# A change to a kernel

A Trainium2 kernel in raw Bass. Each change is traced through the code before it is run; then its result is given, and at the end why.

## The inputs

From the reference program:

~~~python
kernel_name = 'mk_adj_preln_d2_adj_r2_2f3a7f'
~~~

The reference program's inputs, by name, type and shape:

~~~text
x: float32 [4096, 128]
adj: float32 [4096, 4096]
L0_gnn_weight: float32 [128, 128]
L0_gnn_bias: float32 [128]
L1_gnn_weight: float32 [256, 128]
L1_gnn_bias: float32 [128]
~~~

## The kernel

This version passes the check below. Parts that the changes do not touch are left out, as marked.

~~~python
from contextlib import ExitStack
import numpy as np
import concourse.bass as bass
from concourse import mybir
F32 = mybir.dt.float32
F32R = mybir.dt.float32r
I32 = mybir.dt.int32
ACT = mybir.ActivationFunctionType
ALU = mybir.AluOpType
AX_X = mybir.AxisListType.X
P = 128
N = 4096
D = 128
TILES = N // P
BLOCK = 1024
BLOCKS = N // BLOCK
BT = BLOCK // P
PAIRS = TILES // 2
BANK = 512
HALVES = BLOCK // BANK
HALF = BT // 2
UNIT = 2 * BLOCK
SLOTS = 8
HI_BUFS, LO_BUFS = 4, 4
LAYER_UNITS = BLOCKS * PAIRS
PLAIN = 4
assert PLAIN % HI_BUFS == 0 and PLAIN % LO_BUFS == 0 and PLAIN <= SLOTS
LN_EPS = 1e-5
MIN_NORM = 1e-15
BALL = float(np.float32(1.0 - 1e-5))
ATANH_CLIP = float(np.float32(1.0 - 1e-7))
ATANH_BALL = float(0.5 * (np.log1p(np.float64(np.float32(BALL))) - np.log1p(-np.float64(np.float32(BALL)))))
SERIES_BELOW = 0.2
SERIES = [1.0 / (2 * k + 1) for k in range(1, 6)]
ORDER0 = list(range(PAIRS // 2, PAIRS)) + list(range(PAIRS // 2))
ORDER1 = list(range(PAIRS))
assert SLOTS == PAIRS // 2
W0T, W0, W1_SELF, W1_AGG, EYE, CENTER, CONSTS = range(7)
def two_layers(nc, x, x_t, adj_units, consts, bias0, bias1, out):
    with ExitStack() as ctx:
        def sb(name, shape, dt=F32):
            return ctx.enter_context(nc.sbuf_tensor(name, shape, dt))
        def sem(name):
            return ctx.enter_context(nc.semaphore(name))
# ... lines 45 to 48 left out
        h_rows = sb("h_rows", [P, TILES, D])
# ... lines 50 to 56 left out
        b0_row = sb("b0_row", [P, D])
        b1_row = sb("b1_row", [P, D])
        ones = sb("ones", [P, P])
        b0_sq = sb("b0_sq", [P, 1])
        w0t_v = sb("w0t_v", [P, D + 1])
        bs = sb("bs", [P, 8])
        bn6 = sb("bn6", [P, TILES, 6])
        mv = sb("mv", [P, TILES, 2])
        S = 40
        sc = sb("sc", [P, S, TILES])
        row_sums = sb("row_sums", [P, TILES, 2])
        root_tmp = sb("root_tmp", [P, 3, TILES])
        ps_ = sb("ps_", [P, 16, BT])
        half_b = sb("half_b", [P, 2, BT])
        mhalf_b = sb("mhalf_b", [P, BT])
        psum = ctx.enter_context(nc.psum_tensor("psum", [P, 8, BANK], F32))
        turned = psum[:, 4:6, :].rearrange("p a b -> p (a b)")
# ... lines 74 to 78 left out
        made = sem("made")
        setup_v = sem("setup_v")
# ... lines 81 to 87 left out
        kept = sem("kept")
        reduced = sem("reduced")
        row_v = sem("row_v")
        row_a = sem("row_a")
# ... lines 92 to 104 left out
        last_p = sem("last_p")
        stored = sem("stored")
        ident = cst[:, EYE, :]
        def ring_pair(slot):
            return ring[:, slot, :]
        xt_sb = ring[:, 6:8, :].rearrange("p a b -> p (a b)")
        ut = [ring[:, 5, i * BLOCK:(i + 1) * BLOCK] for i in range(2)]
        ut_sq = [ring[:, 4, i * BLOCK:(i + 1) * BLOCK] for i in range(2)]
        mx_sq = [buf[:, i * HALF:(i + 1) * HALF, :] for buf in (tmp_a, tmp_b) for i in range(2)]
        MX_SQ_BUFS = len(mx_sq)
# ... lines 115 to 119 left out
        def _(sp):
            x_tiles = x.rearrange("(t p) d -> p t d", p=P)
            sp.dma_start(cst[:, :, :], consts).then_inc(const_loaded, 16)
            sp.dma_start(b0_col[:, :], bias0.rearrange("(d a) -> d a", a=1)).then_inc(const_loaded, 16)
            sp.dma_start(b0_row[:, :], bias0.rearrange("(a d) -> a d", a=1).broadcast_to([P, D])).then_inc(const_loaded, 16)
            sp.dma_start(b1_row[:, :], bias1.rearrange("(a d) -> a d", a=1).broadcast_to([P, D])).then_inc(const_loaded, 16)
            for c in range(BLOCKS):
                sp.dma_start(xt_sb[:, c * BLOCK:(c + 1) * BLOCK], x_t[:, c * BLOCK:(c + 1) * BLOCK]).then_inc(xt_loaded[c], 16)
                sp.dma_start(x_rows[:, c * BT:(c + 1) * BT, :], x_tiles[:, c * BT:(c + 1) * BT, :]).then_inc(x_loaded[c], 16)
            def load(slot, unit):
                sp.dma_start(ring_pair(slot), adj_units[unit]).then_inc(slot_loaded[slot], 16)
            for u in range(4):
                load(u, ORDER0[u])
            sp.wait_ge(projected, 2 * BLOCKS)
            for u in range(4, SLOTS):
                load(u, ORDER0[u])
            for u in range(SLOTS, PAIRS):
                if u - SLOTS < PLAIN:
                    sp.wait_ge(unit_done, u - SLOTS + 1)
                else:
                    sp.wait_ge(lo_ready, u - SLOTS + 1 - PLAIN)
                load(u % SLOTS, ORDER0[u])
            with sp.Fori(1, BLOCKS) as b:
                for u in range(PAIRS):
                    sp.wait_ge(lo_ready, b * PAIRS + (u - SLOTS + 1 - PLAIN))
                    load(u % SLOTS, b * PAIRS + ORDER0[u])
            for u in range(SLOTS, PAIRS):
                sp.wait_ge(lo_ready, LAYER_UNITS + u - SLOTS + 1 - PLAIN)
                load(u % SLOTS, (BLOCKS - 1) * PAIRS + u)
            with sp.Fori(1, BLOCKS) as b:
                for u in range(PAIRS):
                    sp.wait_ge(lo_ready, b * PAIRS + (LAYER_UNITS + u - SLOTS + 1 - PLAIN))
                    load(u % SLOTS, b * (-PAIRS) + ((BLOCKS - 1) * PAIRS + u))
        @block.gpsimd
        def _(pool):
            nc.gpsimd.memset(ones[:, :], 1.0).then_inc(made, 1)
            nc.gpsimd.memset(half_b[:, :, :], 0.5).then_inc(made, 1)
            nc.gpsimd.memset(mhalf_b[:, :], -0.5).then_inc(made, 1)
            pool.wait_ge(made, 3)
            pool.wait_ge(setup_v, 3)
            nc.gpsimd.tensor_tensor(bs[:, 1:2], bs[:, 0:1], half_b[:, 0, 0:1], ALU.pow).then_inc(setup_g, 1)
            with pool.Fori(1, BLOCKS + 1) as b:
                pool.wait_ge(post_a, (b - 1) * POST_A + POSTA["sums"])
                nc.gpsimd.tensor_tensor(ps_[:, 2:4, :], ps_[:, 0:2, :], half_b[:, :, :], ALU.pow).then_inc(post_g, 1)
                pool.wait_ge(post_v, (b - 1) * POST_V + POSTV["var"])
                nc.gpsimd.tensor_tensor(ps_[:, 12, :], ps_[:, 11, :], mhalf_b[:, :], ALU.pow).then_inc(post_g, 1)
        @block.tensor
        def _(pe):
            pe.wait_ge(const_loaded, 64)
            pe.wait_ge(made, 3)
            pe.wait_ge(setup_v, 1)
            nc.tensor.matmul(setup_ps[:, 0:1], cst[:, W0, :], b0_col[:, :], start=True, stop=True)
            nc.tensor.matmul(setup_ps[:, 1:2], ones[:, :], b0_sq[:, :], start=True, stop=True).then_inc(setup_p, 1)
            pe.wait_ge(setup_v, 3)
            def center(c):
                pe.wait_ge(xt_loaded[c], 16)
                if c >= 2:
                    pe.wait_ge(relued, c - 1)
                for h in range(HALVES):
                    q = slice(h * BANK, (h + 1) * BANK)
                    mm = nc.tensor.matmul(cen[c % 2][:, q], cst[:, CENTER, :], xt_sb[:, c * BLOCK + h * BANK:c * BLOCK + (h + 1) * BANK],
                                          start=True, stop=True)
                mm.then_inc(centered, 1)
            def project(m):
                c, first = m // 2, m % 2 * HALF
                if m == 0:
                    pe.wait_ge(setup_v, 3)
                if m % 2 == 0:
                    pe.wait_ge(relued, c + 1)
                if m >= 2:
                    pe.wait_ge(kept, 3 * (m - 2) + 2)
                for t in range(first, first + HALF):
                    nc.tensor.matmul(mx_all[:, t, 0:D + 1], ut[c % 2][:, t * P:(t + 1) * P], w0t_v[:, :], start=True, stop=True)
                if m % 2 == 0:
                    pe.wait_ge(squared, c + 1)
                for t in range(first, first + HALF):
                    mm = nc.tensor.matmul(mx_all[:, t, D + 1:D + 2], ut_sq[c % 2][:, t * P:(t + 1) * P], ones[:, 0:1], start=True, stop=True)
# ... lines 197 to 204 left out
            def multiply(n0, b, order, feat_waits, hooks, plain=0):
                acc0 = (b % 2) * HALVES
                for u, k in enumerate(order):
                    if u in hooks:
                        hooks[u]()
                    if u < plain and 2 * k in [first for first, _ in GROUPS]:
                        pe.wait_ge(tangent, [first for first, _ in GROUPS].index(2 * k) + 1)
                    if k in feat_waits:
                        pe.wait_ge(feat_hi_ready, feat_waits[k])
                        pe.wait_ge(feat_lo_ready, feat_waits[k])
                    if u < plain:
                        pe.wait_ge(slot_loaded[u], 16)
                        for e in range(2):
                            for h in range(HALVES):
                                mm = nc.tensor.matmul(psum[:, acc0 + h, :], h_rows[:, 2 * k + e, :],
                                                      ring[:, u, e * BLOCK + h * BANK:e * BLOCK + (h + 1) * BANK],
                                                      start=(u == 0 and e == 0), stop=False)
                        mm.then_inc(unit_done, 1)
                        continue
                    hb, lb = u % HI_BUFS, u % LO_BUFS
                    for part, ready, buf in (("hi", hi_ready, adj_hi[:, hb, :]), ("lo", lo_ready, adj_lo[:, lb, :])):
                        pe.wait_ge(ready, n0 + (u + 1 - PLAIN))
                        for e in range(2):
                            for w in ((feat_hi, feat_lo) if part == "hi" else (feat_hi,)):
                                for h in range(HALVES):
                                    mm = nc.tensor.matmul(psum[:, acc0 + h, :], w[:, 2 * k + e, :],
                                                          buf[:, e * BLOCK + h * BANK:e * BLOCK + (h + 1) * BANK],
                                                          start=(plain == 0 and u == 0 and part == "hi" and e == 0 and w is feat_hi),
                                                          stop=(u == PAIRS - 1 and part == "lo" and e == 1))
                    mm.then_inc(unit_done, 1)
            def turn(src, waits):
                for s, v in waits:
                    pe.wait_ge(s, v)
                for t in range(BT):
                    mm = nc.tensor.transpose(turned[:, t * P:(t + 1) * P], src[:, t, :], ident)
                mm.then_inc(turn_done, 1)
            pe.wait_ge(kept, 3 * 2 * BLOCKS - 1)
            multiply(0, 0, ORDER0, {first // 2: g + 1 for g, (first, _) in enumerate(FEATS[:-1])}, {}, plain=PLAIN)
            pe.wait_ge(feat_hi_ready, len(FEATS))
            pe.wait_ge(feat_lo_ready, len(FEATS))
            with pe.Fori(1, BLOCKS) as b:
                multiply(b * PAIRS, b, ORDER0, {}, {
                    1: lambda: turn(tmp_a, [(acc_read, b)])})
            multiply(LAYER_UNITS, 0, ORDER1, {c * BT // 2: NG + c + 1 for c in range(BLOCKS)}, {
                1: lambda: turn(tmp_a, [(acc_read, BLOCKS)])})
            def last_products(n):
                pe.wait_ge(last_a, 2 * n)
                for t in range(BT):
                    nc.tensor.matmul(prod[:, t * D:(t + 1) * D], tmp_b[:, t, :], cst[:, W1_SELF, :], start=True, stop=False)
                    mm = nc.tensor.matmul(prod[:, t * D:(t + 1) * D], tmp_a[:, t, :], cst[:, W1_AGG, :], start=False, stop=True)
                mm.then_inc(last_p, 1)
# ... lines 256 to 262 left out
        def _(act):
            def split_hi(n, u, slot, loads, first=False):
                if loads is not None:
                    act.wait_ge(slot_loaded[slot], loads * 16)
                if not first:
                    act.wait_ge(unit_done, n - HI_BUFS + 1)
                nc.scalar.activation(adj_hi[:, u % HI_BUFS, :], ring_pair(slot), ACT.Copy).then_inc(hi_ready, 1)
            act.wait_ge(setup_v, 4)
            nc.scalar.activation(bs[:, 3:4], bs[:, 2:3], ACT.Tanh).then_inc(setup_a, 1)
            for c in range(BLOCKS + 1):
                if c < BLOCKS:
# ... lines 274 to 277 left out
                if c:
                    for m in (2 * c - 2, 2 * c - 1):
                        here, tiles = slice(m % 2 * HALF, (m % 2 + 1) * HALF), slice(m * HALF, (m + 1) * HALF)
                        act.wait_ge(projected, m + 1)
                        nc.scalar.activation(h_rows[:, tiles, :], mx_all[:, here, 0:D], ACT.Copy).then_inc(kept, 1)
                        nc.scalar.activation(row_sums[:, tiles, :], mx_all[:, here, D:D + 2], ACT.Copy).then_inc(kept, 1)
                        act.wait_ge(kept, 3 * m + 1)
                        if m >= MX_SQ_BUFS:
                            act.wait_ge(reduced, m - MX_SQ_BUFS + 1)
                        nc.scalar.activation(mx_sq[m % MX_SQ_BUFS], h_rows[:, tiles, :], ACT.Square).then_inc(kept, 1)
            act.wait_ge(row_v, ROW["ln1_in"])
            nc.scalar.activation(sc[:, 9, :], sc[:, 8, :], ACT.Ln).then_inc(row_a, 1)
            act.wait_ge(row_v, ROW["tanh_in"])
            nc.scalar.activation(sc[:, 11, :], sc[:, 10, :], ACT.Tanh).then_inc(row_a, 1)
            for u in range(PLAIN, PLAIN + PRE_SPLIT):
                split_hi(u, u, u, 1, first=True)
            act.wait_ge(row_v, ROW["ln2_in"])
            nc.scalar.activation(sc[:, 13, :], sc[:, 12, :], ACT.Ln).then_inc(row_a, 1)
            def copy_acc(count_before, dst, b):
                act.wait_ge(unit_done, count_before)
                acc = psum[:, ((b - 1) % 2) * HALVES:((b - 1) % 2) * HALVES + HALVES, :] if isinstance(b, int) else \
                    psum[:, bass.ds(((b + 1) % 2) * HALVES, HALVES), :]
                return nc.scalar.activation(dst[:, :, :].rearrange("p t d -> p (t d)"), acc.rearrange("p a b -> p (a b)"), ACT.Copy)
            for u in range(PLAIN + PRE_SPLIT, PAIRS + 1):
                if u in FEAT_AT:
                    f = FEAT_AT[u]
                    rows = slice(*FEATS[f])
                    act.wait_ge(tangent, FEAT_TANGENTS[f])
                    nc.scalar.activation(feat_hi[:, rows, :], h_rows[:, rows, :], ACT.Copy).then_inc(feat_hi_ready, 1)
                if u < PAIRS:
                    split_hi(u, u, u % SLOTS, u // SLOTS + 1, first=(u < PLAIN + HI_BUFS))
            nc.scalar.activation(bs[:, 7:8], bs[:, 2:3], ACT.Tanh).then_inc(setup_a, 1)
            def post(b, step):
                base = (b - 1) * POST_A
# ... lines 312 to 319 left out
                elif step == 2:
                    nc.scalar.activation(tmp_c[:, :, :].rearrange("p t d -> p (t d)"), turned, ACT.Relu).then_inc(post_a, 1)
                elif step == 3:
                    act.wait_ge(post_a, base + 2)
# ... lines 324 to 326 left out
                elif step == 4:
                    act.wait_ge(post_v, (b - 1) * POST_V + POSTV["tanh_in"])
                    nc.scalar.activation(ps_[:, 8, :], ps_[:, 7, :], ACT.Tanh).then_inc(post_a, 1)
                elif step == 5:
                    act.wait_ge(post_v, (b - 1) * POST_V + POSTV["shift"])
# ... lines 332 to 336 left out
            POST_AT = {3: 0, 5: 1, 6: 2, 7: 3, 11: 4}
            def layer0_block(b, finish_before):
                for u in range(PAIRS):
                    if u == 1 and finish_before:
                        post(b - 1, 5)
                    if u in POST_AT:
                        post(b, POST_AT[u])
                    split_hi(b * PAIRS + u, u, u % SLOTS, b * 2 + (u // SLOTS + 1))
# ... lines 345 to 347 left out
            def feat_split(c):
                rows = slice(c * BT, (c + 1) * BT)
                act.wait_ge(post_a, (c + 1) * POST_A)
                act.wait_ge(unit_done, LAYER_UNITS - PAIRS + ORDER0.index((c + 1) * BT // 2 - 1) + 1)
                nc.scalar.activation(feat_hi[:, rows, :], h_rows[:, rows, :], ACT.Copy).then_inc(feat_hi_ready, 1)
            PRE = 2 * BLOCKS
            for u in range(PAIRS):
# ... lines 355 to 361 left out
            def last(b, step):
                if step == 0:
                    copy_acc(b * PAIRS + LAYER_UNITS, tmp_a, b).then_inc(last_a, 1)
                elif step == 1:
                    act.wait_ge(turn_done, b + BLOCKS)
                    nc.scalar.activation(tmp_b[:, :, :].rearrange("p t d -> p (t d)"), turned, ACT.Copy).then_inc(last_a, 1)
                else:
                    act.wait_ge(last_v, (b - 1) * LAST_V + LASTV["y"])
                    act.dma_start(out_blocks[b * -1 + BLOCKS], tmp_c[:, :, :]).then_inc(stored, 16)
            out_blocks = out.rearrange("(g t p) d -> g p t d", p=P, t=BT)
            LAST_AT = {3: 0, 5: 1, 11: 2}
# ... lines 373 to 381 left out
        def _(dve):
            V = nc.vector
            def steps(s, names):
                state = {"n": 0}
                def done(ins, name=None):
                    ins.then_inc(s, 1)
                    state["n"] += 1
                    if name:
                        assert names[name] == state["n"], (name, state["n"])
                    return state["n"]
                return done
            def split_lo(n, u, slot, first=False):
                dve.wait_ge(hi_ready, n + (1 - PLAIN))
                if not first:
                    dve.wait_ge(unit_done, n - LO_BUFS + 1)
                V.tensor_tensor(adj_lo[:, u % LO_BUFS, :], ring_pair(slot), adj_hi[:, u % HI_BUFS, :].bitcast(F32),
                                ALU.subtract).then_inc(lo_ready, 1)
            dve.wait_ge(const_loaded, 64)
            V.tensor_tensor(b0_sq[:, :], b0_col[:, :], b0_col[:, :], ALU.mult).then_inc(setup_v, 1)
            dve.wait_ge(setup_p, 1)
            V.tensor_copy(w0t_v[:, D:D + 1], setup_ps[:, 0:1])
            V.tensor_copy(w0t_v[:, 0:D], cst[:, W0T, :]).then_inc(setup_v, 1)
            V.tensor_copy(bs[:, 0:1], setup_ps[:, 1:2]).then_inc(setup_v, 1)
            dve.wait_ge(setup_g, 1)
            V.tensor_scalar(bs[:, 2:3], bs[:, 1:2], MIN_NORM, None, ALU.max).then_inc(setup_v, 1)
            dve.wait_ge(setup_a, 1)
            V.tensor_scalar(bs[:, 4:5], bs[:, 3:4], BALL, None, ALU.min).then_inc(setup_v, 1)
            dve.wait_ge(setup_v, 5)
            V.reciprocal(bs[:, 5:6], bs[:, 2:3]).then_inc(setup_v, 1)
            V.tensor_tensor(bs[:, 6:7], bs[:, 4:5], bs[:, 4:5], ALU.mult).then_inc(setup_v, 1)
            dve.wait_ge(setup_v, 6)
            V.tensor_tensor(bs[:, 0:1], bs[:, 4:5], bs[:, 5:6], ALU.mult).then_inc(setup_v, 1)
            cb, y2 = bs[:, 0:1], bs[:, 6:7]
            dve.wait_ge(setup_v, 8)
            done = steps(row_v, ROW)
            MB = row_sums[:, :, 0]
            def square_ut(c):
                dve.wait_ge(relued, c + 1)
                if c >= 2:
                    dve.wait_ge(projected, 2 * (c - 1))
                V.tensor_tensor(ut_sq[c % 2], ut[c % 2], ut[c % 2], ALU.mult).then_inc(squared, 1)
            def aggregate(c):
                dve.wait_ge(row_v, ROW[f"bn{c}"])
                for t in range(c * BT, (c + 1) * BT):
                    i = V.bn_aggr(mv[:, t, :], bn6[:, t, :])
                if c == BLOCKS - 1:
                    done(i, "aggr")
                    dve.wait_ge(row_v, ROW["aggr"])
                    done(V.tensor_scalar(sc[:, 0, :], mv[:, :, 1], LN_EPS, None, ALU.add), "var")
            square_ut(0)
            square_ut(1)
            for c in range(BLOCKS):
# ... lines 434 to 440 left out
                for m in (2 * c, 2 * c + 1):
                    dve.wait_ge(kept, 3 * m + 3)
                    V.tensor_reduce(sc[:, 2, m * HALF:(m + 1) * HALF], mx_sq[m % MX_SQ_BUFS], AX_X, ALU.add).then_inc(reduced, 1)
                if c + 2 < BLOCKS:
                    square_ut(c + 2)
                if c < BLOCKS - 1:
                    aggregate(c)
            dve.wait_ge(reduced, 2 * BLOCKS)
            dve.wait_ge(kept, 3 * 2 * BLOCKS)
            done(V.tensor_copy(sc[:, 1, :], row_sums[:, :, 1]), "sums")
            def r(i):
                return sc[:, i, :]
            def need(n):
                dve.wait_ge(row_v, n)
            def artanh(w, ratio, t, ln_name, ln_out, ln_count):
                done(V.tensor_scalar(r(t), r(w), -1.0, 1.0, ALU.mult, ALU.add))
                n = done(V.tensor_tensor(r(t + 3), r(w), r(w), ALU.mult))
                need(n)
                n = done(V.reciprocal(r(t + 1), r(t)))
                need(n)
                done(V.scalar_tensor_tensor(out=r(ratio), in0=r(w), scalar=1.0, in1=r(t + 1), op0=ALU.add, op1=ALU.mult), ln_name)
                n = done(V.tensor_scalar(r(t + 2), r(t + 3), SERIES[-1], None, ALU.mult))
                for co in SERIES[-2::-1]:
                    need(n)
                    n = done(V.scalar_tensor_tensor(out=r(t + 2), in0=r(t + 2), scalar=co, in1=r(t + 3), op0=ALU.add, op1=ALU.mult))
                need(n)
                done(V.tensor_scalar(r(t + 1), r(w), SERIES_BELOW, None, ALU.is_ge))
                n = done(V.scalar_tensor_tensor(out=r(t + 3), in0=r(t + 2), scalar=1.0, in1=r(w), op0=ALU.add, op1=ALU.mult))
                need(n)
                dve.wait_ge(row_a, ln_count)
                n = done(V.scalar_tensor_tensor(out=r(t), in0=r(ln_out), scalar=0.5, in1=r(t + 3), op0=ALU.mult, op1=ALU.subtract))
                need(n)
                n = done(V.tensor_tensor(r(t + 2), r(t), r(t + 1), ALU.mult))
                need(n)
                n = done(V.tensor_tensor(r(t + 4), r(t + 2), r(t + 3), ALU.add))
                need(n)
            def root(v, out_inv, out_root, shape):
                y, a = out_inv, root_tmp[:, 0:shape, :]
                i = done(V.tensor_scalar(a.bitcast(I32), v.bitcast(I32), 1, None, ALU.logical_shift_right))
                need(i)
                i = done(V.tensor_scalar(y.bitcast(I32), a.bitcast(I32), -1, 0x5F3759DF, ALU.mult, ALU.add))
                for _ in range(3):
                    need(i)
                    i = done(V.scalar_tensor_tensor(out=a, in0=y, scalar=-0.5, in1=v, op0=ALU.mult, op1=ALU.mult))
                    need(i)
                    i = done(V.tensor_tensor(a, a, y, ALU.mult))
                    need(i)
                    i = done(V.scalar_tensor_tensor(out=y, in0=a, scalar=1.5, in1=y, op0=ALU.add, op1=ALU.mult))
                need(i)
                if out_root is not None:
                    done(V.tensor_tensor(out_root[0], out_root[1], out_root[2], ALU.mult), out_root[3])
            need(ROW["sums"])
            root(sc[:, 0:3, :], sc[:, 3:6, :], (sc[:, 4:6, :], sc[:, 1:3, :], sc[:, 4:6, :], "roots"), 3)
            need(ROW["roots"])
            RSTD, UN, MN_ = r(3), r(4), r(5)
            done(V.tensor_tensor(r(15), UN, RSTD, ALU.mult))
            n = done(V.tensor_tensor(r(16), MN_, RSTD, ALU.mult))
            need(n)
            done(V.tensor_scalar(r(17), r(15), MIN_NORM, None, ALU.max))
            done(V.tensor_scalar(r(18), r(16), MIN_NORM, None, ALU.max))
            n = done(V.tensor_scalar(r(19), r(15), MIN_NORM, ATANH_CLIP, ALU.max, ALU.min))
            need(n)
            done(V.reciprocal(r(20), r(17)))
            n = done(V.reciprocal(r(21), r(18)))
            need(n)
            done(V.tensor_tensor(r(22), r(18), r(20), ALU.mult))
            artanh(19, 8, 23, "ln1_in", 9, 1)
            done(V.tensor_tensor(r(10), r(22), r(27), ALU.mult), "tanh_in")
            n = done(V.tensor_tensor(r(28), RSTD, r(21), ALU.mult))
            need(n)
            n = done(V.tensor_tensor(r(29), r(28), MB, ALU.mult))
            dve.wait_ge(row_a, 2)
            n = done(V.tensor_scalar(r(30), r(11), BALL, None, ALU.min))
            need(n)
            PN = r(30)
            done(V.tensor_tensor(r(31), PN, PN, ALU.mult))
            done(V.scalar_tensor_tensor(out=r(15), in0=r(29), scalar=cb, in1=PN, op0=ALU.mult, op1=ALU.mult))
            n = done(V.tensor_tensor(r(32), r(28), PN, ALU.mult))
            need(n)
            done(V.tensor_scalar(r(16), r(15), 2.0, 1.0, ALU.mult, ALU.add))
            n = done(V.tensor_scalar(r(17), r(31), -1.0, 1.0, ALU.mult, ALU.add))
            need(n)
            done(V.tensor_scalar(r(18), r(16), y2, None, ALU.add))
            n = done(V.scalar_tensor_tensor(out=r(20), in0=r(31), scalar=y2, in1=r(16), op0=ALU.mult, op1=ALU.add))
            need(n)
            n = done(V.tensor_scalar(r(21), r(20), MIN_NORM, None, ALU.max))
            need(n)
            n = done(V.reciprocal(r(22), r(21)))
            need(n)
            done(V.tensor_tensor(r(33), r(18), r(22), ALU.mult))
            n = done(V.tensor_tensor(r(34), r(17), r(22), ALU.mult))
            need(n)
            done(V.tensor_tensor(r(35), r(33), PN, ALU.mult))
            done(V.tensor_tensor(r(36), r(33), r(34), ALU.mult))
            done(V.tensor_scalar(r(37), r(34), y2, None, ALU.mult))
            n = done(V.tensor_scalar(r(38), r(15), 2.0, None, ALU.mult))
            need(n)
            done(V.tensor_tensor(r(16), r(35), r(35), ALU.mult))
            done(V.tensor_tensor(r(17), r(36), r(38), ALU.mult))
            n = done(V.tensor_tensor(r(18), r(37), r(34), ALU.mult))
            need(n)
            n = done(V.tensor_tensor(r(20), r(16), r(17), ALU.add))
            need(n)
            n = done(V.tensor_tensor(r(21), r(20), r(18), ALU.add))
            need(n)
            done(V.tensor_scalar(r(6), r(21), 0.0, None, ALU.max), "zn2")
            need(ROW["zn2"])
            root(sc[:, 6:7, :], sc[:, 15:16, :], (sc[:, 7, :], sc[:, 6, :], sc[:, 15, :], "zn"), 1)
            need(ROW["zn"])
            done(V.tensor_scalar(r(39), r(7), MIN_NORM, None, ALU.max))
            n = done(V.tensor_scalar(r(19), r(7), MIN_NORM, BALL, ALU.max, ALU.min))
            need(n)
            n = done(V.reciprocal(r(20), r(39)))
            artanh(19, 12, 23, "ln2_in", 13, 3)
            n = done(V.tensor_tensor(r(21), r(27), r(20), ALU.mult))
            need(n)
            done(V.tensor_tensor(r(22), r(21), r(33), ALU.mult))
            n = done(V.tensor_tensor(r(35), r(21), r(34), ALU.mult))
            need(n)
            done(V.tensor_tensor(r(36), r(22), r(32), ALU.mult))
            n = done(V.tensor_scalar(r(37), r(35), cb, None, ALU.mult))
            need(n)
            bias_part = [tmp_a, tmp_b]
            def tangent_of(g):
                rows, n = slice(*GROUPS[g]), GROUPS[g][1] - GROUPS[g][0]
                V.tensor_tensor(bias_part[g % 2][:, 0:n, :], b0_row[:, None, :].broadcast_to([P, n, D]),
                                r(37)[:, rows, None].broadcast_to([P, n, D]), ALU.mult).then_inc(row_v, 1)
                need(ROW_END + g + 1)
                for t in range(n):
                    j = GROUPS[g][0] + t
                    i = V.scalar_tensor_tensor(out=h_rows[:, j, :], in0=h_rows[:, j, :], scalar=sc[:, 36, j:j + 1],
                                               in1=bias_part[g % 2][:, t, :], op0=ALU.mult, op1=ALU.add)
                i.then_inc(tangent, 1)
            def tangent_lo(f):
                rows = slice(*FEATS[f])
                dve.wait_ge(feat_hi_ready, f + 1)
                V.tensor_tensor(feat_lo[:, rows, :], h_rows[:, rows, :], feat_hi[:, rows, :].bitcast(F32),
                                ALU.subtract).then_inc(feat_lo_ready, 1)
            ROW_END = n
            assert ROW_END == ROW["end"], ROW_END
# ... lines 581 to 592 left out
                def did(ins, count):
                    ins.then_inc(post_v, 1)
# ... lines 595 to 605 left out
                    did(V.tensor_scalar(q(7), q(10), MIN_NORM, None, ALU.max), POSTV["tanh_in"])
# ... lines 607 to 628 left out
                    did(V.tensor_scalar(q(11), mv[:, 0:BT, 1], LN_EPS, None, ALU.add), POSTV["var"])
# ... lines 630 to 633 left out
            def before_post(b, step):
                if step in (4, 5):
                    dve.wait_ge(post_v, (b - 1) * POST_V + POSTV[{4: "x", 5: "bn"}[step]])
            POST_AT = {9: 2, 11: 3, 12: 4, 13: 5, 14: 6}
# ... lines 638 to 643 left out
            def feat_split(c):
                rows = slice(c * BT, (c + 1) * BT)
                dve.wait_ge(feat_hi_ready, NG + c + 1)
                V.tensor_tensor(feat_lo[:, rows, :], h_rows[:, rows, :], feat_hi[:, rows, :].bitcast(F32),
                                ALU.subtract).then_inc(feat_lo_ready, 1)
            for u in range(PAIRS):
                split_lo(LAYER_UNITS + u, u, u % SLOTS)
# ... lines 651 to 655 left out
            def last(b, step):
                v0 = (b - 1) * LAST_V
                rows = bass.ds(b * -BT + TILES, BT) if not isinstance(b, int) else slice(TILES - b * BT, TILES - b * BT + BT)
                if step == 0:
                    V.tensor_copy(tmp_c[:, :, :], h_rows[:, rows, :]).then_inc(last_v, 1)
                else:
                    dve.wait_ge(last_p, b)
                    V.tensor_tensor(tmp_c[:, :, :], prod.rearrange("p (t d) -> p t d", d=D),
                                    b1_row[:, None, :].broadcast_to([P, BT, D]), ALU.add).then_inc(last_v, 1)
                    dve.wait_ge(last_v, v0 + 2)
                    V.scalar_tensor_tensor(out=tmp_c[:, :, :].rearrange("p t d -> p (t d)"),
                                           in0=tmp_c[:, :, :].rearrange("p t d -> p (t d)"), scalar=0.0,
                                           in1=x_rows[:, rows, :].rearrange("p t d -> p (t d)"),
                                           op0=ALU.max, op1=ALU.add).then_inc(last_v, 1)
            with dve.Fori(1, BLOCKS) as b:
                for u in range(PAIRS):
# ... lines 672 to 676 left out
                dve.wait_ge(stored, b * 16)
            last(BLOCKS, 0)
            last(BLOCKS, 1)
ROW = {"bn0": 1, "bn1": 2, "bn2": 3, "bn3": 4, "aggr": 5, "var": 6, "sums": 7, "roots": 19, "ln1_in": 31, "tanh_in": 42,
       "zn2": 66, "zn": 78, "ln2_in": 85, "end": 100}
POSTV = {"tanh_in": 6, "x": 10, "bn": 11, "var": 13, "shift": 14}
POSTA = {"sums": 3, "tanh": 4}
POST_V, POST_A = 14, 5
LASTV = {"h": 1, "y": 3}
LAST_V = 3
GROUPS = [(16, 18), (18, 24), (24, 32), (0, 8), (8, 16)]
FEATS = [(24, 32), (0, 8), (8, 16), (16, 24)]
FEAT_TANGENTS = [3, 4, 5, 2]
NG = len(FEATS)
PRE_SPLIT = 2
TANGENT_BEFORE = {4: [2], 7: [3], 9: [4]}
FEAT_LO_BEFORE = {5: [0], 8: [1], 11: [2], 13: [3]}
FEAT_AT = {8: 0, 9: 1, 11: 2, 13: 3}
KEPT_POST_ACT = {3: [0], 5: [1, 2], 6: [3], 8: [4], 11: [5]}
KEPT_FEAT_ACT = {0: [0], 3: [1], 4: [2], 11: [3]}
KEPT_POST_DVE = {7: [2], 8: [3, 4, 5], 9: [6]}
KEPT_FEAT_DVE = {0: [0], 3: [1], 4: [2], 11: [3]}
def kernel(x, adj, L0_gnn_weight, L0_gnn_bias, L1_gnn_weight, L1_gnn_bias):
    import concourse.bacc as bacc
    from concourse.bass_utils import run_bass_kernel_spmd
    x, adj, w0, w1 = (np.ascontiguousarray(a) for a in (x, adj, L0_gnn_weight, L1_gnn_weight))
# ... lines 703 to 712 left out
    args = [nc.dram_tensor(k, a.shape, mybir.dt.from_np(a.dtype), kind="ExternalInput").ap() for k, a in arrays.items()]
    args.append(nc.dram_tensor("out", (N, D), F32, kind="ExternalOutput").ap())
# ... lines 715 to 718 left out
~~~

## The check

Each version is built for the chip and then run in the instruction-level simulator with its race detector on. The run must end, and the outputs must be finite and agree with the reference within bounds. A version can fail by a data race, a semaphore race, a deadlock, NaN or inf, wrong values, a read of memory that it has not written, or a refusal by the build. The simulator fills memory that was never written with NaN and refuses most reads of bytes that still belong to an earlier tile.

## Change 1, to the kernel above

~~~diff
--- before.py
+++ after.py
@@ -30,8 +30,8 @@
 BALL = float(np.float32(1.0 - 1e-5))
 ATANH_CLIP = float(np.float32(1.0 - 1e-7))
 ATANH_BALL = float(0.5 * (np.log1p(np.float64(np.float32(BALL))) - np.log1p(-np.float64(np.float32(BALL)))))
-SERIES_BELOW = 0.2
-SERIES = [1.0 / (2 * k + 1) for k in range(1, 6)]
+SERIES_BELOW = 0.15
+SERIES = [1.0 / (2 * k + 1) for k in range(1, 4)]
 ORDER0 = list(range(PAIRS // 2, PAIRS)) + list(range(PAIRS // 2))
 ORDER1 = list(range(PAIRS))
 assert SLOTS == PAIRS // 2
@@ -59,13 +59,12 @@
         ones = sb("ones", [P, P])
         b0_sq = sb("b0_sq", [P, 1])
         w0t_v = sb("w0t_v", [P, D + 1])
-        bs = sb("bs", [P, 8])
+        bs = sb("bs", [P, 10])
         bn6 = sb("bn6", [P, TILES, 6])
         mv = sb("mv", [P, TILES, 2])
-        S = 40
-        sc = sb("sc", [P, S, TILES])
+        sc = sb("sc", [P, 40, TILES])
         row_sums = sb("row_sums", [P, TILES, 2])
-        root_tmp = sb("root_tmp", [P, 3, TILES])
+        root_tmp = sb("root_tmp", [P, 6, TILES])
         ps_ = sb("ps_", [P, 16, BT])
         half_b = sb("half_b", [P, 2, BT])
         mhalf_b = sb("mhalf_b", [P, BT])
@@ -105,6 +104,11 @@
         last_p = sem("last_p")
         stored = sem("stored")
         ident = cst[:, EYE, :]
+        rstd = sc[:, 3, :]
+        (w1, ratio1, log1, stretched, tanh_arg, tanh_out, unit, xy_p, pn, x2, xy_2, gain, A, B, den, Ax, xB, BB,
+         rden) = (sc[:, 14 + i, :] for i in range(19))
+        alpha, beta, num, over, inv = w1, log1, stretched, tanh_arg, xB
+        zn, w2_, zm, rz, ratio2, log2, shrunk = tanh_out, unit, xy_p, pn, x2, xy_2, gain
         def ring_pair(slot):
             return ring[:, slot, :]
         xt_sb = ring[:, 6:8, :].rearrange("p a b -> p (a b)")
@@ -165,8 +169,12 @@
                 nc.gpsimd.tensor_tensor(ps_[:, 12, :], ps_[:, 11, :], mhalf_b[:, :], ALU.pow).then_inc(post_g, 1)
         @block.tensor
         def _(pe):
+            def warm_up(count):
+                for _ in range(count):
+                    nc.tensor.matmul(turned[:, 0:P], ones[:, :], ones[:, :], start=True, stop=True)
+            pe.wait_ge(made, 3)
+            warm_up(8)
             pe.wait_ge(const_loaded, 64)
-            pe.wait_ge(made, 3)
             pe.wait_ge(setup_v, 1)
             nc.tensor.matmul(setup_ps[:, 0:1], cst[:, W0, :], b0_col[:, :], start=True, stop=True)
             nc.tensor.matmul(setup_ps[:, 1:2], ones[:, :], b0_sq[:, :], start=True, stop=True).then_inc(setup_p, 1)
@@ -238,6 +246,8 @@
                 for t in range(BT):
                     mm = nc.tensor.transpose(turned[:, t * P:(t + 1) * P], src[:, t, :], ident)
                 mm.then_inc(turn_done, 1)
+            pe.wait_ge(row_v, ROW["ln2_in"])
+            warm_up(8)
             pe.wait_ge(kept, 3 * 2 * BLOCKS - 1)
             multiply(0, 0, ORDER0, {first // 2: g + 1 for g, (first, _) in enumerate(FEATS[:-1])}, {}, plain=PLAIN)
             pe.wait_ge(feat_hi_ready, len(FEATS))
@@ -286,13 +296,13 @@
                             act.wait_ge(reduced, m - MX_SQ_BUFS + 1)
                         nc.scalar.activation(mx_sq[m % MX_SQ_BUFS], h_rows[:, tiles, :], ACT.Square).then_inc(kept, 1)
             act.wait_ge(row_v, ROW["ln1_in"])
-            nc.scalar.activation(sc[:, 9, :], sc[:, 8, :], ACT.Ln).then_inc(row_a, 1)
+            nc.scalar.activation(log1, ratio1, ACT.Ln).then_inc(row_a, 1)
             act.wait_ge(row_v, ROW["tanh_in"])
-            nc.scalar.activation(sc[:, 11, :], sc[:, 10, :], ACT.Tanh).then_inc(row_a, 1)
+            nc.scalar.activation(tanh_out, tanh_arg, ACT.Tanh).then_inc(row_a, 1)
             for u in range(PLAIN, PLAIN + PRE_SPLIT):
                 split_hi(u, u, u, 1, first=True)
             act.wait_ge(row_v, ROW["ln2_in"])
-            nc.scalar.activation(sc[:, 13, :], sc[:, 12, :], ACT.Ln).then_inc(row_a, 1)
+            nc.scalar.activation(log2, ratio2, ACT.Ln).then_inc(row_a, 1)
             def copy_acc(count_before, dst, b):
                 act.wait_ge(unit_done, count_before)
                 acc = psum[:, ((b - 1) % 2) * HALVES:((b - 1) % 2) * HALVES + HALVES, :] if isinstance(b, int) else \
@@ -413,8 +423,12 @@
             V.tensor_tensor(bs[:, 0:1], bs[:, 4:5], bs[:, 5:6], ALU.mult).then_inc(setup_v, 1)
             cb, y2 = bs[:, 0:1], bs[:, 6:7]
             dve.wait_ge(setup_v, 8)
+            cb_2, y2_1 = bs[:, 8:9], bs[:, 9:10]
+            V.tensor_scalar(cb_2, cb, 2.0, None, ALU.mult).then_inc(setup_v, 1)
+            V.tensor_scalar(y2_1, y2, 1.0, None, ALU.add).then_inc(setup_v, 1)
+            dve.wait_ge(setup_v, 10)
             done = steps(row_v, ROW)
-            MB = row_sums[:, :, 0]
+            dot_b = row_sums[:, :, 0]
             def square_ut(c):
                 dve.wait_ge(relued, c + 1)
                 if c >= 2:
@@ -448,127 +462,130 @@
             dve.wait_ge(reduced, 2 * BLOCKS)
             dve.wait_ge(kept, 3 * 2 * BLOCKS)
             done(V.tensor_copy(sc[:, 1, :], row_sums[:, :, 1]), "sums")
-            def r(i):
-                return sc[:, i, :]
             def need(n):
                 dve.wait_ge(row_v, n)
-            def artanh(w, ratio, t, ln_name, ln_out, ln_count):
-                done(V.tensor_scalar(r(t), r(w), -1.0, 1.0, ALU.mult, ALU.add))
-                n = done(V.tensor_tensor(r(t + 3), r(w), r(w), ALU.mult))
+            def artanh_times(w, ratio, log, logs, out, tmp, ratio_name, out_name, factor):
+                t, rt, s, w2, wk, wm, hk = (sc[:, tmp + i, :] for i in range(7))
+                i_t = done(V.tensor_scalar(t, w, -1.0, 1.0, ALU.mult, ALU.add))
+                i_w2 = done(V.tensor_tensor(w2, w, w, ALU.mult))
+                i_hk = done(V.tensor_scalar(hk, w, SERIES_BELOW, 0.5, ALU.is_ge, ALU.mult))
+                need(i_t)
+                i_rt = done(V.reciprocal(rt, t))
+                need(i_w2)
+                i_s = done(V.tensor_scalar(s, w2, SERIES[2], None, ALU.mult))
+                need(i_rt)
+                done(V.scalar_tensor_tensor(out=ratio, in0=w, scalar=1.0, in1=rt, op0=ALU.add, op1=ALU.mult), ratio_name)
+                k, i_k = factor()
+                need(i_s)
+                i_s = done(V.scalar_tensor_tensor(out=s, in0=s, scalar=SERIES[1], in1=w2, op0=ALU.add, op1=ALU.mult))
+                need(i_k)
+                i_wk = done(V.tensor_tensor(wk, w, k, ALU.mult))
+                need(i_s)
+                i_s = done(V.scalar_tensor_tensor(out=s, in0=s, scalar=SERIES[0], in1=w2, op0=ALU.add, op1=ALU.mult))
+                need(max(i_wk, i_hk))
+                i_wm = done(V.scalar_tensor_tensor(out=wm, in0=w, scalar=SERIES_BELOW, in1=wk, op0=ALU.is_lt, op1=ALU.mult))
+                i_hk = done(V.tensor_tensor(hk, hk, k, ALU.mult))
+                need(i_wm)
+                i_s = done(V.scalar_tensor_tensor(out=s, in0=s, scalar=1.0, in1=wm, op0=ALU.add, op1=ALU.mult))
+                need(i_hk)
+                dve.wait_ge(row_a, logs)
+                i_l = done(V.tensor_tensor(t, log, hk, ALU.mult))
+                need(i_l)
+                return done(V.tensor_tensor(out, t, s, ALU.add), out_name)
+            def root(v, y, a, b):
+                i = done(V.tensor_scalar(a.bitcast(I32), v.bitcast(I32), 1, None, ALU.logical_shift_right))
+                need(i)
+                i = done(V.tensor_scalar(y.bitcast(I32), a.bitcast(I32), -1, 0x5F3759DF, ALU.mult, ALU.add))
+                need(i)
+                i = done(V.tensor_tensor(a, y, v, ALU.mult))
+                need(i)
+                i = done(V.tensor_tensor(a, a, y, ALU.mult))
+                need(i)
+                i = done(V.tensor_scalar(b, a, 0.375, -1.25, ALU.mult, ALU.add))
+                need(i)
+                i = done(V.tensor_tensor(b, b, a, ALU.mult))
+                need(i)
+                i = done(V.scalar_tensor_tensor(out=y, in0=b, scalar=1.875, in1=y, op0=ALU.add, op1=ALU.mult))
+                need(i)
+                i = done(V.scalar_tensor_tensor(out=a, in0=y, scalar=-0.5, in1=v, op0=ALU.mult, op1=ALU.mult))
+                need(i)
+                i = done(V.tensor_tensor(a, a, y, ALU.mult))
+                need(i)
+                i = done(V.scalar_tensor_tensor(out=y, in0=a, scalar=1.5, in1=y, op0=ALU.add, op1=ALU.mult))
+                need(i)
+            root(sc[:, 0:3, :], sc[:, 3:6, :], root_tmp[:, 0:3, :], root_tmp[:, 3:6, :])
+            n = done(V.tensor_tensor(sc[:, 6:8, :], sc[:, 4:6, :], sc[:, 1:3, :], ALU.mult))
+            need(n)
+            n = done(V.tensor_tensor(sc[:, 8:10, :], sc[:, 6:8, :], rstd[:, None, :].broadcast_to([P, 2, TILES]), ALU.mult))
+            need(n)
+            n = done(V.tensor_scalar(w1, sc[:, 8, :], MIN_NORM, ATANH_CLIP, ALU.max, ALU.min))
+            norms = done(V.tensor_scalar(sc[:, 10:12, :], sc[:, 8:10, :], MIN_NORM, None, ALU.max))
+            need(n)
+            def stretch():
+                need(norms)
+                n = done(V.reciprocal(sc[:, 12:14, :], sc[:, 10:12, :]))
                 need(n)
-                n = done(V.reciprocal(r(t + 1), r(t)))
-                need(n)
-                done(V.scalar_tensor_tensor(out=r(ratio), in0=r(w), scalar=1.0, in1=r(t + 1), op0=ALU.add, op1=ALU.mult), ln_name)
-                n = done(V.tensor_scalar(r(t + 2), r(t + 3), SERIES[-1], None, ALU.mult))
-                for co in SERIES[-2::-1]:
-                    need(n)
-                    n = done(V.scalar_tensor_tensor(out=r(t + 2), in0=r(t + 2), scalar=co, in1=r(t + 3), op0=ALU.add, op1=ALU.mult))
-                need(n)
-                done(V.tensor_scalar(r(t + 1), r(w), SERIES_BELOW, None, ALU.is_ge))
-                n = done(V.scalar_tensor_tensor(out=r(t + 3), in0=r(t + 2), scalar=1.0, in1=r(w), op0=ALU.add, op1=ALU.mult))
-                need(n)
-                dve.wait_ge(row_a, ln_count)
-                n = done(V.scalar_tensor_tensor(out=r(t), in0=r(ln_out), scalar=0.5, in1=r(t + 3), op0=ALU.mult, op1=ALU.subtract))
-                need(n)
-                n = done(V.tensor_tensor(r(t + 2), r(t), r(t + 1), ALU.mult))
-                need(n)
-                n = done(V.tensor_tensor(r(t + 4), r(t + 2), r(t + 3), ALU.add))
-                need(n)
-            def root(v, out_inv, out_root, shape):
-                y, a = out_inv, root_tmp[:, 0:shape, :]
-                i = done(V.tensor_scalar(a.bitcast(I32), v.bitcast(I32), 1, None, ALU.logical_shift_right))
-                need(i)
-                i = done(V.tensor_scalar(y.bitcast(I32), a.bitcast(I32), -1, 0x5F3759DF, ALU.mult, ALU.add))
-                for _ in range(3):
-                    need(i)
-                    i = done(V.scalar_tensor_tensor(out=a, in0=y, scalar=-0.5, in1=v, op0=ALU.mult, op1=ALU.mult))
-                    need(i)
-                    i = done(V.tensor_tensor(a, a, y, ALU.mult))
-                    need(i)
-                    i = done(V.scalar_tensor_tensor(out=y, in0=a, scalar=1.5, in1=y, op0=ALU.add, op1=ALU.mult))
-                need(i)
-                if out_root is not None:
-                    done(V.tensor_tensor(out_root[0], out_root[1], out_root[2], ALU.mult), out_root[3])
-            need(ROW["sums"])
-            root(sc[:, 0:3, :], sc[:, 3:6, :], (sc[:, 4:6, :], sc[:, 1:3, :], sc[:, 4:6, :], "roots"), 3)
-            need(ROW["roots"])
-            RSTD, UN, MN_ = r(3), r(4), r(5)
-            done(V.tensor_tensor(r(15), UN, RSTD, ALU.mult))
-            n = done(V.tensor_tensor(r(16), MN_, RSTD, ALU.mult))
-            need(n)
-            done(V.tensor_scalar(r(17), r(15), MIN_NORM, None, ALU.max))
-            done(V.tensor_scalar(r(18), r(16), MIN_NORM, None, ALU.max))
-            n = done(V.tensor_scalar(r(19), r(15), MIN_NORM, ATANH_CLIP, ALU.max, ALU.min))
-            need(n)
-            done(V.reciprocal(r(20), r(17)))
-            n = done(V.reciprocal(r(21), r(18)))
-            need(n)
-            done(V.tensor_tensor(r(22), r(18), r(20), ALU.mult))
-            artanh(19, 8, 23, "ln1_in", 9, 1)
-            done(V.tensor_tensor(r(10), r(22), r(27), ALU.mult), "tanh_in")
-            n = done(V.tensor_tensor(r(28), RSTD, r(21), ALU.mult))
-            need(n)
-            n = done(V.tensor_tensor(r(29), r(28), MB, ALU.mult))
+                return stretched, done(V.tensor_tensor(stretched, sc[:, 11, :], sc[:, 12, :], ALU.mult))
+            artanh_times(w1, ratio1, log1, 1, tanh_arg, 33, "ln1_in", "tanh_in", stretch)
+            n = done(V.tensor_tensor(unit, rstd, sc[:, 13, :], ALU.mult))
+            need(n)
+            done(V.scalar_tensor_tensor(out=xy_p, in0=unit, scalar=cb_2, in1=dot_b, op0=ALU.mult, op1=ALU.mult))
             dve.wait_ge(row_a, 2)
-            n = done(V.tensor_scalar(r(30), r(11), BALL, None, ALU.min))
-            need(n)
-            PN = r(30)
-            done(V.tensor_tensor(r(31), PN, PN, ALU.mult))
-            done(V.scalar_tensor_tensor(out=r(15), in0=r(29), scalar=cb, in1=PN, op0=ALU.mult, op1=ALU.mult))
-            n = done(V.tensor_tensor(r(32), r(28), PN, ALU.mult))
-            need(n)
-            done(V.tensor_scalar(r(16), r(15), 2.0, 1.0, ALU.mult, ALU.add))
-            n = done(V.tensor_scalar(r(17), r(31), -1.0, 1.0, ALU.mult, ALU.add))
-            need(n)
-            done(V.tensor_scalar(r(18), r(16), y2, None, ALU.add))
-            n = done(V.scalar_tensor_tensor(out=r(20), in0=r(31), scalar=y2, in1=r(16), op0=ALU.mult, op1=ALU.add))
-            need(n)
-            n = done(V.tensor_scalar(r(21), r(20), MIN_NORM, None, ALU.max))
-            need(n)
-            n = done(V.reciprocal(r(22), r(21)))
-            need(n)
-            done(V.tensor_tensor(r(33), r(18), r(22), ALU.mult))
-            n = done(V.tensor_tensor(r(34), r(17), r(22), ALU.mult))
-            need(n)
-            done(V.tensor_tensor(r(35), r(33), PN, ALU.mult))
-            done(V.tensor_tensor(r(36), r(33), r(34), ALU.mult))
-            done(V.tensor_scalar(r(37), r(34), y2, None, ALU.mult))
-            n = done(V.tensor_scalar(r(38), r(15), 2.0, None, ALU.mult))
-            need(n)
-            done(V.tensor_tensor(r(16), r(35), r(35), ALU.mult))
-            done(V.tensor_tensor(r(17), r(36), r(38), ALU.mult))
-            n = done(V.tensor_tensor(r(18), r(37), r(34), ALU.mult))
-            need(n)
-            n = done(V.tensor_tensor(r(20), r(16), r(17), ALU.add))
-            need(n)
-            n = done(V.tensor_tensor(r(21), r(20), r(18), ALU.add))
-            need(n)
-            done(V.tensor_scalar(r(6), r(21), 0.0, None, ALU.max), "zn2")
-            need(ROW["zn2"])
-            root(sc[:, 6:7, :], sc[:, 15:16, :], (sc[:, 7, :], sc[:, 6, :], sc[:, 15, :], "zn"), 1)
-            need(ROW["zn"])
-            done(V.tensor_scalar(r(39), r(7), MIN_NORM, None, ALU.max))
-            n = done(V.tensor_scalar(r(19), r(7), MIN_NORM, BALL, ALU.max, ALU.min))
-            need(n)
-            n = done(V.reciprocal(r(20), r(39)))
-            artanh(19, 12, 23, "ln2_in", 13, 3)
-            n = done(V.tensor_tensor(r(21), r(27), r(20), ALU.mult))
-            need(n)
-            done(V.tensor_tensor(r(22), r(21), r(33), ALU.mult))
-            n = done(V.tensor_tensor(r(35), r(21), r(34), ALU.mult))
-            need(n)
-            done(V.tensor_tensor(r(36), r(22), r(32), ALU.mult))
-            n = done(V.tensor_scalar(r(37), r(35), cb, None, ALU.mult))
-            need(n)
+            n = done(V.tensor_scalar(pn, tanh_out, BALL, None, ALU.min))
+            need(n)
+            done(V.tensor_tensor(x2, pn, pn, ALU.mult))
+            n = done(V.tensor_tensor(xy_2, xy_p, pn, ALU.mult))
+            n_g = done(V.tensor_tensor(gain, unit, pn, ALU.mult))
+            need(n)
+            n_a = done(V.tensor_scalar(A, xy_2, y2_1, None, ALU.add))
+            n_b = done(V.tensor_scalar(B, x2, -1.0, 1.0, ALU.mult, ALU.add))
+            n_d = done(V.scalar_tensor_tensor(out=den, in0=x2, scalar=y2, in1=xy_2, op0=ALU.mult, op1=ALU.add))
+            need(n_a)
+            done(V.tensor_tensor(Ax, A, x2, ALU.mult))
+            need(n_b)
+            n = done(V.tensor_tensor(xB, xy_2, B, ALU.mult))
+            done(V.tensor_tensor(BB, B, B, ALU.mult))
+            need(n_d)
+            n_d = done(V.tensor_scalar(den, den, 1.0, MIN_NORM, ALU.add, ALU.max))
+            need(n)
+            n = done(V.tensor_tensor(Ax, Ax, xB, ALU.add))
+            need(n_d)
+            done(V.reciprocal(rden, den))
+            need(n)
+            n = done(V.tensor_tensor(Ax, Ax, A, ALU.mult))
+            done(V.tensor_tensor(alpha, A, gain, ALU.mult))
+            need(n)
+            n = done(V.scalar_tensor_tensor(out=num, in0=BB, scalar=y2, in1=Ax, op0=ALU.mult, op1=ALU.add))
+            n_e = done(V.tensor_scalar(beta, B, cb, None, ALU.mult))
+            need(n)
+            n = done(V.tensor_scalar(num, num, 0.0, None, ALU.max))
+            need(n_e)
+            done(V.tensor_tensor(alpha, alpha, rden, ALU.mult))
+            done(V.tensor_tensor(beta, beta, rden, ALU.mult))
+            need(n)
+            done(V.tensor_tensor(over, num, rden, ALU.mult))
+            root(num, inv, root_tmp[:, 0, :], root_tmp[:, 1, :])
+            n = done(V.tensor_tensor(zn, over, inv, ALU.mult))
+            need(n)
+            n = done(V.tensor_scalar(w2_, zn, MIN_NORM, BALL, ALU.max, ALU.min))
+            n_z = done(V.tensor_scalar(zm, zn, MIN_NORM, None, ALU.max))
+            need(n)
+            def shrink():
+                need(n_z)
+                return rz, done(V.reciprocal(rz, zm))
+            n = artanh_times(w2_, ratio2, log2, 3, shrunk, 33, "ln2_in", None, shrink)
+            need(n)
+            done(V.tensor_tensor(alpha, alpha, shrunk, ALU.mult))
+            n = done(V.tensor_tensor(beta, beta, shrunk, ALU.mult), "end")
             bias_part = [tmp_a, tmp_b]
             def tangent_of(g):
                 rows, n = slice(*GROUPS[g]), GROUPS[g][1] - GROUPS[g][0]
                 V.tensor_tensor(bias_part[g % 2][:, 0:n, :], b0_row[:, None, :].broadcast_to([P, n, D]),
-                                r(37)[:, rows, None].broadcast_to([P, n, D]), ALU.mult).then_inc(row_v, 1)
+                                beta[:, rows, None].broadcast_to([P, n, D]), ALU.mult).then_inc(row_v, 1)
                 need(ROW_END + g + 1)
                 for t in range(n):
                     j = GROUPS[g][0] + t
-                    i = V.scalar_tensor_tensor(out=h_rows[:, j, :], in0=h_rows[:, j, :], scalar=sc[:, 36, j:j + 1],
+                    i = V.scalar_tensor_tensor(out=h_rows[:, j, :], in0=h_rows[:, j, :], scalar=alpha[:, j:j + 1],
                                                in1=bias_part[g % 2][:, t, :], op0=ALU.mult, op1=ALU.add)
                 i.then_inc(tangent, 1)
             def tangent_lo(f):
@@ -677,8 +694,8 @@
                 dve.wait_ge(stored, b * 16)
             last(BLOCKS, 0)
             last(BLOCKS, 1)
-ROW = {"bn0": 1, "bn1": 2, "bn2": 3, "bn3": 4, "aggr": 5, "var": 6, "sums": 7, "roots": 19, "ln1_in": 31, "tanh_in": 42,
-       "zn2": 66, "zn": 78, "ln2_in": 85, "end": 100}
+ROW = {"bn0": 1, "bn1": 2, "bn2": 3, "bn3": 4, "aggr": 5, "var": 6, "sums": 7, "ln1_in": 27, "tanh_in": 37,
+       "ln2_in": 79, "end": 90}
 POSTV = {"tanh_in": 6, "x": 10, "bn": 11, "var": 13, "shift": 14}
 POSTA = {"sums": 3, "tanh": 4}
 POST_V, POST_A = 14, 5
~~~

### Trace

1. Hunks in order:
 - `SERIES_BELOW` goes to 0.15, `SERIES` to three terms.
 - `bs` widens to 10, `root_tmp` to 6 rows.
 - Names are given to `sc` rows 3 and 14..32, with aliases.
 - PE gets `warm_up`, writing `turned[:, 0:P]` (bank 4), at the start and after `row_v >= ln2_in`.
 - ACT's two `Ln` and one `Tanh` use named rows.
 - DVE adds `cb_2` and `y2_1` with `setup_v` to 10.
 - The row chain on DVE is rewritten (`artanh_times`, `root`, the projection algebra).
 - `tangent_of` reads `beta` and `alpha`.
 - The `ROW` table is renumbered.

2. Space: `bs` grows by 8 B per partition and `root_tmp` by 3*32*4 = 384 B. The growth is small.

3. Do the first eight matmuls read written memory and a free bank? `pe.wait_ge(made, 3)` precedes `warm_up(8)`, and `ones` is the first of those memsets. The output is bank 4, with start and stop set. The later writers of that bank are also PE, and the page on TensorE states that matmuls complete in program order. Readers of `turned` wait on `turn_done`. Closed.

4. Can the second `warm_up` overwrite projections still being read? It waits for `row_v >= 79`. DVE reaches that only after `dve.wait_ge(kept, 3 * 2 * BLOCKS)`, that is 24, so ACT has read every projection. DVE's chain up to 79 waits on nothing from PE after the projections, so no cycle forms.

5. Setup: the DVE increments reach 8, `dve.wait_ge(setup_v, 8)` holds, then `cb_2` and `y2_1` make 10, followed by the wait for 10. Other engines wait for at most 4 in the printed lines. Closed by `dve.wait_ge(setup_v, 10)`.

6. The counts of `row_v`.
 - `sums` = 7. The first `root` has ten instructions, 8..17. Products 18 and 19, `w1` 20, `norms` 21.
 - First `artanh_times`: t 22, w2 23, hk 24, rt 25, s 26, ratio 27, matching `ln1_in`. `stretch` 28, 29; s 30, wk 31, s 32, wm 33, hk 34, s 35, product 36, out 37, matching `tanh_in`.
 - `unit` 38, `xy_p` 39, `pn` 40, `x2` 41, `xy_2` 42, `gain` 43, A 44, B 45, `den` 46, Ax 47, xB 48, BB 49, `den` 50, Ax 51, `rden` 52, Ax 53, `alpha` 54, `num` 55, `beta` 56, `num` 57, `alpha` 58, `beta` 59, `over` 60.
 - Second `root` 61..70, `zn` 71, `w2_` 72, `zm` 73. Second artanh: 74..78, ratio 79, matching `ln2_in`. `rz` 80, then 81..88. `alpha` 89, `beta` 90, matching `end`. All assertions hold.

7. Row aliases. `beta` is row 16 (`log1`): ACT's write was taken through `row_a >= 1` before instruction 36, and `beta` is written at 56. `over` is row 18 (`tanh_arg`): ACT read it before `row_a >= 2`, and the write is at 60. `ratio2` and `log2` are rows 23 and 24 (`x2`, `xy_2`), last read by 48. Scratch rows 33..39 are disjoint from 14..32. No clash.

8. Same-engine reads after writes inside the algebra. `Ax` 47 follows `need(44)`; `xB` 48 follows `need(45)`; the in-place `den` follows `need(46)`; `Ax + xB` follows `need(48)`; `rden` follows `need(50)`; `num` 55 follows `need(53)`; the `alpha` and `beta` scalings follow `need(56)`, covering 52 and 54; `over` and `root` follow `need(57)`. In `artanh_times`, wm follows `need(max(i_wk, i_hk))`, the last s follows `need(i_wm)`, and the sum follows `need(i_l)`. Each edge has a wait.

9. Does the start of the first `root` have its wait? The writer is `done(V.tensor_copy(sc[:, 1, :], row_sums[:, :, 1]), "sums")`, which raises `row_v` to 7. The removed block held `need(ROW["sums"])` directly before its `root`. In the new text only function definitions stand between the copy and `root(sc[:, 0:3, :], ...)`. The first instruction of `root` is the shift that reads `v`, rows 0..2, row 1 among them. The next wait, `need(i)` with i = 8, comes after that read has been issued.

10. Can the earlier waits cover it? `dve.wait_ge(reduced, 8)` and `dve.wait_ge(kept, 24)` stand before the copy. They cover row 2 and the inputs of the copy, not the copy's own write of row 1. The copy and the shift are adjacent DVE instructions. The Trainium skill, in its VectorE page, says the drain between DVE instructions does not make a same-engine read after write safe; it reports stale tails of a just-written tile. The access to `sc[:, 1, :]` is therefore unordered on every schedule.

11. A second place: the old code put `need(n)` after the last write of r(37). The new code ends in `n = done(V.tensor_tensor(beta, beta, shrunk, ALU.mult), "end")` with none. `tangent_of` reads `beta` first and only then waits for `ROW_END + g + 1`. The lines between the assertion and the first call are partly left out, so a wait there cannot be excluded. The same holds for `alpha`, though that read comes after the wait for 91.

12. Values: `alpha` = A * gain * rden * shrunk, `beta` = B * cb * rden * shrunk, and `num` = A²x² + A·B·2xy + B²y², which agrees with the old rows. At w = 0.15 the first dropped series term is about w^8/9 = 3e-8. `num` = 0 gives `over` = 0 times a finite `inv`, so no NaN. Operands of the row chain are in SBUF, fp32 or, in `root`, int32 views; nothing looks illegal.

13. Weighing: counts, PSUM use, aliases and arithmetic hold. The first fault met is the shift in `root` reading `sc[:, 1, :]` right after the unwaited copy; the `beta` read comes later and depends in part on unseen lines. The forecast is a data race on `sc`.

Verdict before the run: it fails with a data race (chance of passing: 7 in 100).

### Result

The version failed with a data race.

~~~text
RaceCondition: Single-core race (core 0)
READ(sc) without proper synchronization with prior op WRITE(sc) which is DVE instruction #89, but this READ is only synchronized with DVE instructions through #88.
Prior Instruction I-2430 : DVE TensorCopy wait:S[kept]>=24 out=[dt.float32@sc_set+32:[[1280, 128], [1, 32]]] in=[dt.float32@row_sums_set+1:[[64, 128], [2, 32]]]  update:S[row_v]++1
Current Instruction I-2431 : DVE TensorScalarPtr out=[dt.int32@root_tmp_set:[[192, 128], [1, 96]]] in=[dt.int32@sc_set:[[1280, 128], [1, 96]], 1] op0=AluOpType.logical_shift_right reverse0=False op1=AluOpType.bypass reverse1=False apply_transpose=False is_tensor_scalar_addr=False is_scalar_tensor_tensor=False is_tensor_tensor_scan=False negate_second_output=False  update:S[row_v]++1
~~~

## Trying a fix

Steps 9 and 10 found this fault. The message's write, DVE instruction #89 (I-2430), is the `sums` TensorCopy into `sc` at offset 32, row 1; I-2431 is `root`'s shift over 96 elements, rows 0..2, synchronized only through #88. Step 11's `beta` slip is mended too.

~~~diff
--- before.py
+++ after.py
@@ -514,4 +514,5 @@
                 i = done(V.scalar_tensor_tensor(out=y, in0=a, scalar=1.5, in1=y, op0=ALU.add, op1=ALU.mult))
                 need(i)
+            need(ROW["sums"])
             root(sc[:, 0:3, :], sc[:, 3:6, :], root_tmp[:, 0:3, :], root_tmp[:, 3:6, :])
             n = done(V.tensor_tensor(sc[:, 6:8, :], sc[:, 4:6, :], sc[:, 1:3, :], ALU.mult))
@@ -578,4 +579,5 @@
             done(V.tensor_tensor(alpha, alpha, shrunk, ALU.mult))
             n = done(V.tensor_tensor(beta, beta, shrunk, ALU.mult), "end")
+            need(n)
             bias_part = [tmp_a, tmp_b]
             def tangent_of(g):
~~~

The wait for `row_v` at 7 orders the copy before the shift, and the wait for 90 orders the last writes of `alpha` and `beta` before `tangent_of`. Both counts come from earlier DVE instructions, so neither wait can block, and neither adds an increment, so the `ROW` assertions stand. The other reads in the chain have their waits. What remains is a hidden clash of the warm-up matmuls with unprinted lines, or a value error; both look unlikely. Chance of passing: 89 in 100.

The patched version passed the check.

The pass confirms that the patch removes the reported race and, in the simulator, that no second fault follows; the patched version was not run on a chip. The patch cures the fault with a wait for 7 and gives up no part of the change. The try calls the `beta` read a slip, which rests on left-out lines before the first `tangent_of` call: it is only likely, and no run tested `need(n)` alone.

## Why change 1 failed

The deciding rule comes from the message and from the Trainium skill's VectorE page: DVE program order and the drain do not make a same-engine read after write safe. The check asks for a wait that covers the write, for example on its own count or on that of a later DVE instruction, or for an explicit drain. Before the change, `need(ROW["sums"])` directly before `root` supplied it, and a `need(n)` after the last row write stood before `tangent_of`.

A chip may be exposed as well: the page measured stale data between some pairs of adjacent DVE instructions. This exact pair was not run on one.

The trace in hindsight. Step 9 decided it, by noticing that `need(ROW["sums"])` had gone, and step 10 ruled out the waits on `reduced` and `kept`. The recount gives 27, 37, 79 and 90 for `row_v`, as in step 6. Step 3's free bank rests partly on left-out definitions such as `setup_ps`. Step 11's possible second fault, the unwaited `beta`, has its `need(n)` in the patched version; whether an unseen line also waited stays open, since the failing run stopped earlier. Step 11 goes too far where it says that the same holds for `alpha`: the wait for 91 comes before that read and includes the write of `alpha` at 89. The pass of the patched version supports, in the simulator, the aliases, counts and arithmetic of steps 6 to 8 and 12.

To carry over. When a chain of DVE instructions is rewritten with finer waits, check the seams: the first read after the unchanged producer and the first use after the last write each need a wait that covers that write, for example on its own count or a later one, or an explicit drain, even on the same engine.
